# Wider record chunks (R = 8) in the edge sort, with even row one-hots moved to GpSimd and join and chunk steps rescheduled

A Trainium2 kernel in raw Bass, reviewed for correctness before it was run.

## The reference

~~~python
import numpy as np
import jax
import jax.numpy as jnp
def _softmax(x, axis=-1):
    return jax.nn.softmax(x, axis=axis)
def _gelu(x):
    return jax.nn.gelu(x, approximate=True)
def _silu(x):
    return jax.nn.silu(x)
def _sigmoid(x):
    return jax.nn.sigmoid(x)
def _layernorm(x, axis=-1, eps=1e-05):
    m = jnp.mean(x, axis=axis, keepdims=True)
    v = jnp.var(x, axis=axis, keepdims=True)
    return (x - m) / jnp.sqrt(v + eps)
def _scatter_add(tgt, idx, src, axis=0):
    return tgt.at[idx].add(src)
def _segment_sum(src, seg, n):
    return jax.ops.segment_sum(src, seg, n)
kernel_name = 'mk_gnn_preln_d1_gnn_r8_98e71b'
def setup_inputs(seed: int=0):
    np.random.seed(seed)
    _w = jnp.asarray
    def _rec_inputs():
        import jax
        import jax.numpy as jnp
        _gk = jax.random.key(seed)
        x = -0.0005121 + 1.001 * jax.random.normal(jax.random.fold_in(_gk, 1), (12500, 64), jnp.float32)
        _s = jax.random.randint(jax.random.fold_in(_gk, 2), (100000,), 0, 12500, jnp.int32)
        _d = jax.random.randint(jax.random.fold_in(_gk, 3), (100000,), 0, 12500, jnp.int32)
        _loop = jnp.arange(12500, dtype=jnp.int32)
        src = jnp.concatenate([_s, _d, _loop])
        dst = jnp.concatenate([_d, _s, _loop])
        _o = jnp.argsort(dst, stable=True)
        src = src[_o]
        dst = dst[_o]
        edge_weight1 = jax.random.uniform(jax.random.fold_in(_gk, 12), (212500, 1), jnp.float32, 0.0, 0.999999)
        return (x, src, dst, edge_weight1)
    x, src, dst, edge_weight1 = _rec_inputs()
    def _L0_gnn_setup():
        import jax, jax.numpy as jnp
        import numpy as np
        N_NODES = 6250
        N_EDGES = 100000
        NODE_NF = 64
        HIDDEN_NF = 128
        def _linear_params(key, fan_in, fan_out):
            kw, kb = jax.random.split(key)
            bound = 1.0 / np.sqrt(fan_in)
            W = jax.random.uniform(kw, (fan_in, fan_out), minval=-bound, maxval=bound, dtype=jnp.float32)
            b = jax.random.uniform(kb, (fan_out,), minval=-bound, maxval=bound, dtype=jnp.float32)
            return (W, b)
        key = jax.random.key(seed)
        ks = jax.random.split(key, 8)
        h = jax.random.normal(ks[0], (N_NODES, NODE_NF), dtype=jnp.float32)
        row = jax.random.randint(ks[1], (N_EDGES,), 0, N_NODES)
        col = jax.random.randint(ks[2], (N_EDGES,), 0, N_NODES)
        dist = jax.random.uniform(ks[3], (N_EDGES, 1), dtype=jnp.float32)
        eW1, eb1 = _linear_params(ks[4], 2 * NODE_NF + 1, HIDDEN_NF)
        eW2, eb2 = _linear_params(ks[5], HIDDEN_NF, HIDDEN_NF)
        nW1, nb1 = _linear_params(ks[6], HIDDEN_NF + NODE_NF, HIDDEN_NF)
        nW2, nb2 = _linear_params(ks[7], HIDDEN_NF, NODE_NF)
        return {'h': h, 'row': row, 'col': col, 'dist': dist, 'eW1': eW1, 'eb1': eb1, 'eW2': eW2, 'eb2': eb2, 'nW1': nW1, 'nb1': nb1, 'nW2': nW2, 'nb2': nb2}
    _L0_gnn_all = _L0_gnn_setup()
    _L0_gnn_in = {k: v for k, v in _L0_gnn_all.items() if k in ('eW1', 'eb1', 'eW2', 'eb2', 'nW1', 'nb1', 'nW2', 'nb2')}
    del _L0_gnn_all
    return {'x': x, 'src': src, 'dst': dst, 'edge_weight1': edge_weight1, 'L0_gnn_eW1': _L0_gnn_in['eW1'], 'L0_gnn_eb1': _L0_gnn_in['eb1'], 'L0_gnn_eW2': _L0_gnn_in['eW2'], 'L0_gnn_eb2': _L0_gnn_in['eb2'], 'L0_gnn_nW1': _L0_gnn_in['nW1'], 'L0_gnn_nb1': _L0_gnn_in['nb1'], 'L0_gnn_nW2': _L0_gnn_in['nW2'], 'L0_gnn_nb2': _L0_gnn_in['nb2']}
def reference(x, src, dst, edge_weight1, L0_gnn_eW1, L0_gnn_eb1, L0_gnn_eW2, L0_gnn_eb2, L0_gnn_nW1, L0_gnn_nb1, L0_gnn_nW2, L0_gnn_nb2):
    import jax
    import jax.numpy as jnp
    def _L0_gnn_ref(h, row, col, dist, eW1, eb1, eW2, eb2, nW1, nb1, nW2, nb2):
        import jax, jax.numpy as jnp
        import numpy as np
        N_NODES = 6250
        N_EDGES = 100000
        NODE_NF = 64
        HIDDEN_NF = 128
        def _linear_params(key, fan_in, fan_out):
            kw, kb = jax.random.split(key)
            bound = 1.0 / np.sqrt(fan_in)
            W = jax.random.uniform(kw, (fan_in, fan_out), minval=-bound, maxval=bound, dtype=jnp.float32)
            b = jax.random.uniform(kb, (fan_out,), minval=-bound, maxval=bound, dtype=jnp.float32)
            return (W, b)
        edge_in = jnp.concatenate([h[row], h[col], dist], axis=1)
        e = jax.nn.silu(edge_in @ eW1 + eb1)
        e = jax.nn.silu(e @ eW2 + eb2)
        agg = jax.ops.segment_sum(e, row, num_segments=h.shape[0])
        node_in = jnp.concatenate([h, agg], axis=1)
        out = jax.nn.silu(node_in @ nW1 + nb1) @ nW2 + nb2
        return out
    h = jnp.maximum(_layernorm(x, axis=-1), 0.0)
    x = x + _L0_gnn_ref(h, src, dst, edge_weight1, L0_gnn_eW1, L0_gnn_eb1, L0_gnn_eW2, L0_gnn_eb2, L0_gnn_nW1, L0_gnn_nb1, L0_gnn_nW2, L0_gnn_nb2)
    return x
_drawn_inputs = setup_inputs
def setup_inputs(seed=0):
    import zlib
    import numpy as np
    out = dict(_drawn_inputs(seed))
    spreads = {}
    factors = {'edge_weight1': 43.543, 'L0_gnn_eb1': 2.706, 'L0_gnn_nb1': 4.602}
    for name, (base, spread) in spreads.items():
        noise = np.random.default_rng([zlib.crc32(name.encode()), seed]).standard_normal(out[name].shape)
        drawn = base * np.exp(spread * noise) if base else spread * noise
        out[name] = jnp.asarray(drawn.astype(out[name].dtype))
    for name, factor in factors.items():
        out[name] = (out[name] * factor).astype(out[name].dtype)
    return out
~~~

## The kernel before

This version passed the check below.

Parts that the change does not touch are left out, as marked.

~~~python
import concourse.bass as bass
from concourse import mybir
from contextlib import ExitStack
N, NF, HF = 12500, 64, 128
E = 212500
P = 128
NB = (N + P - 1) // P
NPAD = NB * P
LAST = N - (NB - 1) * P
NBIN = NB + 1
C = 1664
LASTC = E - (P - 1) * C
GC = 4
SC = 32
NS = C // SC
LR = 2
R = 1 << LR
CHB = ((SC * P + NBIN * (R - 1)) // R + NBIN + P - 1) // P
CH = CHB * P
CW = CHB * R
U = 4
NG = 440
NT = NG * U
TRASH = NT * P // R
SIDE0 = TRASH + NS * CH
CPT = P // R
assert E // R + NB * CPT <= NT * CPT
NFC = N // 512
LASTF = (N - NFC * 512) // 4
assert NFC * 512 + 4 * LASTF == N and NG % 8 == 0
EPS = 1e-5
POSB = 13
ND = 24 - POSB
HC = SC // 2
# ... lines 35 to 37 left out
def gnn(nc, x, src, dst, ew, eW1, eb1, eW2, eb2, nW1, nb1, nW2, nb2, out):
    fp32, bf16, i32, fp16 = mybir.dt.float32, mybir.dt.bfloat16, mybir.dt.int32, mybir.dt.float16
    ALU, ACT, AX = mybir.AluOpType, mybir.ActivationFunctionType, mybir.AxisListType
    ds = bass.ds
    rec_d = nc.dram_tensor("rec_d", (SIDE0 + 4 * P, R * 4), fp32).ap()
    rows_d = rec_d[0:TRASH, :].rearrange("c (r w) -> (c r) w", w=4)
    q_d = nc.dram_tensor("q_d", (NPAD, HF), fp32).ap()
    hT_d = nc.dram_tensor("hT_d", (NF, NPAD + P), fp32).ap()
    u_d = nc.dram_tensor("u_d", (HF, NPAD), fp32).ap()
    with ExitStack() as ctx:
        def sb(name, shape, dt):
            return ctx.enter_context(nc.sbuf_tensor(name, shape, dt))
        def sem(name):
            return ctx.enter_context(nc.semaphore(name))
# ... lines 52 to 59 left out
        LD = sb("LD", [P, ND, P], bf16)
        Um = sb("Um", [P, P], bf16)
        NMI = sb("NMI", [P, P], bf16)
# ... lines 63 to 76 left out
        P3 = [P3all[:, q * NPAD:(q + 1) * NPAD] for q in range(3)]
        XA = P3all[:, 0:2 * NFC * 4 * NF].bitcast(fp32).rearrange("p (c f) -> p c f", f=4 * NF)
        UA = P3all[:, 2 * NFC * 4 * NF:2 * NFC * 4 * NF + 2 * NPAD].bitcast(fp32)
        BIG = sb("BIG", [P, NPAD], fp32)
        AGG = BIG
        def part(a, n):
            return BIG[:, a:a + n]
        VAL = part(0, 2 * C).rearrange("p (c w) -> p c w", w=2)
        SRC = part(2 * C, C).bitcast(i32)
        DST = part(3 * C, C).bitcast(i32)
        AO = [part(2 * C + k * GC * P, GC * P).rearrange("p (c a) -> p c a", a=P) for k in range(4)]
        o1 = 2 * C + 4 * GC * P
        BV = [part(o1 + k * 16 * CW, 16 * CW).rearrange("p (c v b) -> p c v b", v=2, b=CW) for k in range(2)]
        assert o1 + 32 * CW <= 4 * C
        o1 = 4 * C
        OHB = [part(o1 + k * 8 * CW, 8 * CW).rearrange("p (c b) -> p c b", b=CW) for k in range(2)]
        o1 += 16 * CW
        T32 = part(o1, C).bitcast(i32)
        AB = [part(o1 + k * GC * P, GC * P).rearrange("p (c a) -> p c a", a=P) for k in range(2)]
        o1 += 2 * GC * P
        OREC = o1
        REC = [part(o1 + k * CW * 4, CW * 4) for k in range(4)]
        o1 += 16 * CW
        HOT = SC * NBIN
        OHA = part(NPAD - HOT, HOT).bitcast(bf16)
        assert max(o1, 4 * C + 16 * CW + C) <= NPAD - HOT
        OHS = sb("OHS", [P, 2 * HOT], bf16)
        OH = [t.rearrange("p (u b r) -> p u b r", r=4, b=NBIN) for t in (OHA, OHS[:, :])]
        TWv = P3all[:, 0:2 * C].bitcast(fp32)
        BKN, LO = (P3all[:, a * C:(a + 1) * C] for a in (2, 3))
        NH = C // HC
        NQC = 4
        QC = C // NQC
        NF1 = NH // 8
        o1 = 4 * C
        HD = (NBIN + 15) // 16
        PLN = [P3all[:, o1 + j * (HD + 16) * QC:o1 + (j + 1) * (HD + 16) * QC] for j in range(2)]
        OA = [t[:, 0:HD * QC].rearrange("p (c h k) -> p c h k", h=HD, k=4) for t in PLN]
        OB = [t[:, HD * QC:].rearrange("p (l c) -> p l c", c=QC) for t in PLN]
# ... lines 116 to 121 left out
        SUMS = [scratch(4 * HD, 256).bitcast(fp16) for j in range(2)]
        CNT = scratch(HD, NH * 8).bitcast(fp16).rearrange("p (s l) -> p s l", l=16)
        SPREAD = scratch(HD, 8 * P).bitcast(fp16).rearrange("p (l b) -> p l b", b=P)
        PICK = scratch(4 * HD, 2 * HD).bitcast(fp16)[:, 0:4 * HD]
        BOFF = scratch(HD, P)
        Lf, DM = scratch(P, P), scratch(P, P)
        CN2 = scratch(P, NH).rearrange("p (s j) -> p s j", j=2)
        BT = sb("BT", [1, NT], i32)
        BK = sb("BK", [P, C], bf16)
        IO4 = sb("IO4", [P, NBIN, 4], bf16)
        GA = sb("GA", [P, 4 * U * HF], fp32)
# ... lines 133 to 138 left out
        DG = ga([P, 4 * NBIN], fp32)
# ... lines 140 to 148 left out
        SI = ga([P, NS], fp32)
        IDX = [ga([P, CHB], i32) for k in range(4)]
        cl = ga([P, 8], fp32)
        cli = ga([P, 1], i32)
        POS = [ga([P, 2 * SC], fp32) for k in range(2)]
        AF = [ga([P, 2 * SC], fp32) for k in range(2)]
        AFn = [ga([P, 2 * SC], fp32) for k in range(2)]
        BF = [ga([P, 2 * SC], fp32) for k in range(2)]
        PI = ga([P, 2 * SC], i32)
# ... lines 158 to 162 left out
        CB = 7
        NCH = NB // CB
        XC = [sb(f"XC{j}", [P, CB, NF], fp32) for j in range(2)]
        XM = sb("XM", [P, CB, NF], fp32)
        SQ = sb("SQ", [P, CB, NF], fp32)
        H = [sb(f"H{j}", [P, CB, NF], fp32) for j in range(2)]
# ... lines 169 to 171 left out
        HT = [sb(f"HT{j}", [NF, CB * P], fp32) for j in range(2)]
        QS = [sb(f"QS{j}", [P, CB, HF], fp32) for j in range(2)]
        RS = [sb(f"RS{j}", [P, HF], fp32) for j in range(2)]
        RB = [sb(f"RB{k}", [P, U, 4], fp32) for k in range(8)]
        IX = [sb(f"IX{k}", [P, U], i32) for k in range(8)]
        G = [GA[:, k * HF:(k + 1) * HF] for k in range(4 * U)]
        OHb = [OHS[:, k * 512:(k + 1) * 512].rearrange("p (u a) -> p u a", a=P) for k in range(4)]
        OHT = [OHS[:, 2048 + k * 512:2048 + (k + 1) * 512] for k in range(2)]
        ED = sb("ED", [P, 8 * 512], fp32)
        OHf = [ED[:, k * 512:(k + 1) * 512].rearrange("p (u a) -> p u a", a=P) for k in range(4)]
        E1 = [ED[:, (4 + k) * 512:(5 + k) * 512] for k in range(2)]
        E2 = [ED[:, (6 + k) * 512:(7 + k) * 512] for k in range(2)]
        F1 = E1 + E2
        IOJ = ED[:, 0:CH // 2].bitcast(fp16)
        IR = (NT + 15) // 16
        INI = ED[:, 3072:3072 + IR * 4]
        BV = BV + [ED[:, CH // 2:CH // 2 + 16 * CW].rearrange("p (c v b) -> p c v b", v=2, b=CW)]
        assert 16 * CW <= CH // 2
        DCI = ED[:, CH:CH + CHB]
        IOT = ED[:, 3584:3584 + NG]
        o1 = CH + CHB
        def ed(cols):
            nonlocal o1
            o1 += cols
            assert o1 <= 3072
            return ED[:, o1 - cols:o1]
        SIDE = [ed(R * 4) for k in range(4)]
        XI, SJ, S1, AIX = ed(NS + 1), ed(NS), ed(NS), ed(NS).bitcast(i32)
        ee3 = ed(NS * 3 // 2).bitcast(bf16).rearrange("p (s k) -> p s k", k=3)
        lT = ed(NS)
        MM = ed(CH // 2 + 1).bitcast(bf16)
        MT = ed(256).bitcast(bf16)
        RS = RS + [ed(HF)]
        banks = [ctx.enter_context(nc.psum_tensor(f"bk{i}", [P, 512], fp32)) for i in range(8)]
        TPb = [banks[k][:, :].bitcast(bf16)[:, 0:512] for k in range(2)]
        HU = HT[0][:, 0:P]
        US = QS[0][:, 0, :]
        XL = GA[:, 0:4 * NF]
        names = ("hl um uc us fa es sp bt pk oq sm cs rr hc fb cst io w ms ed edc o1 f1 cc lb tl tb df dq m mb o2 p2 tt lbb bi cm vw ps bv ab a1 so mm dd dr up rec a2 ai sd acc ix "
                 "xm sq h t1 ht pq p1 r1 p2c p3 qc fin htd qd ini scat0 scat1 scat2 scat3 "
                 "gt oh st ad tp z1 z2 ap oT of e1 e2 zero var rt hd fz fu fo fd outs one").split()
        s = {n: sem("s_" + n) for n in names}
        s_x = [sem(f"s_x{j}") for j in range(2)]
        s_hq = [sem(f"s_hq{j}") for j in range(2)]
        s_rec = [sem(f"s_rec{k}") for k in range(8)]
        s_g = [sem(f"s_g{k}") for k in range(4 * U)]
        QC3 = 3
        NQ = NFC // QC3 + 1
        assert NFC % QC3 == 0
        s_fx = [sem(f"s_fx{k}") for k in range(NQ)]
        s_fy = [sem(f"s_fy{k}") for k in range(NQ)]
        s_v = sem("s_v")
        NW = 12
# ... lines 225 to 229 left out
        NU = 2 * SC // GC
        NR = NS // 2 * NU
        OFF = 2 * NU + 2
        NSLOT = NR + NU
        def step(t):
            a = t - t % 2 * (NU + 1)
            i = a // (2 * NU) * 2 + t % 2
            return (i, a % (2 * NU) // 2) if a >= 0 and i < NS // 2 else None
        when = {x: n for n, x in enumerate(x for x in map(step, range(NSLOT)) if x)}
        def batch(b):
            return b // 8, b % 8 * 2
        LEAD = 2
        def lone(v):
            return v % 8 in (0, 2, 4)
        def node_steps(parts):
            at = {}
            for q in range(NCH):
                t0 = 24 + 30 * q
                for name, off, f in parts:
                    if off is None:
                        for b in range(CB):
                            at.setdefault(t0 + 12 + 3 * b + name, []).append((f, q, b))
                    else:
                        at.setdefault(t0 + off, []).append((f, q, None))
            return at
        full = (P - 1) * C
# ... lines 256 to 272 left out
        def _(e):
            e.wait_ge(s["ms"], 3)
            for t, a, sm in ((SRC, src, s["es"]), (DST, dst, s["ed"])):
                for r0, r1 in ((0, 112), (112, P - 1)):
                    e.dma_start(t[r0:r1, :], a[r0 * C:r1 * C].rearrange("(p c) -> p c", c=C)).then_inc(sm, 16)
                e.dma_start(t[P - 1:P, 0:LASTC], a[full:E].rearrange("(p c) -> p c", c=LASTC)).then_inc(sm, 16)
            e.wait_ge(s["ini"], 1)
            init_d = rec_d[0:16 * IR * P // R, :].rearrange("c (r w) -> (c r) w", w=4)
            for k in range(16):
                e.dma_start(init_d.rearrange("(a p r) w -> a p (r w)", a=16, p=P)[k], INI).then_inc(s["zero"], 16)
            for t, a in ((W1ab[:, 0, :], eW1[0:NF, :]), (W1ab[:, 1, :], eW1[NF:2 * NF, :]),
                         (c_bc[:, :], eW1[2 * NF:2 * NF + 1, :].broadcast_to([P, HF])),
# ... lines 285 to 289 left out
                e.dma_start(t, a).then_inc(s["w"], 16)
            def load_x(t, c0, nb, sm):
                rows = x[c0 * P:min(N, (c0 + nb) * P), :]
                k = rows.shape[0] // P
                e.dma_start(t[:, 0:k, :], rows[0:k * P, :].rearrange("(b p) f -> p b f", p=P)).then_inc(sm, 16)
                if k < nb:
                    e.dma_start(t[0:LAST, k, :], rows[k * P:, :]).then_inc(sm, 16)
            def load_next(q):
                ge(e, s["xm"], q - 1)
                if q == NCH - 1:
                    e.wait_ge(s["ms"], 4)
                load_x(XC[q % 2], q * CB, CB, s_x[q % 2])
            def side(q):
                e.wait_ge(s[f"scat{q % 4}"], 16 * CHB * (q // 4 + 1))
                e.wait_ge(s["acc"], 16 * max(1, q - 2))
                e.dma_start(SIDE[q % 4][0:NB, :], rec_d[SIDE0 + q % 4 * P:SIDE0 + q % 4 * P + NB, :])\
                 .then_inc(s["sd"], 16)
            load_next(0)
            for t in range(32, OFF + 8 * (NS + 2)):
# ... lines 309 to 317 left out
            for k in range(4):
                e.wait_ge(s[f"scat{k}"], 16 * CHB * (NS // 4))
            e.wait_ge(s["acc"], 16 * (NS + 1))
            rg = rows_d.rearrange("(g u p) w -> p g u w", p=P, u=U)
            def load_rec(i, k):
# ... lines 323 to 332 left out
            e.wait_ge(s["z1"], NG)
            e.wait_ge(s["us"], 16 * NB)
            def load_u(q):
                a, b = q * QC3 * 512, min(NPAD, (q + 1) * QC3 * 512)
# ... lines 337 to 354 left out
        def _(e):
            e.memset(SRC[:, LASTC:C], NB * P).then_inc(s["ms"], 1)
            e.memset(DST[:, LASTC:C], 0).then_inc(s["ms"], 1)
            e.memset(TWv[:, LASTC:C], 0.0).then_inc(s["ms"], 1)
            e.iota(iof[:, :], pattern=[[1, P]], base=0, channel_multiplier=0,
                   allow_small_or_imprecise_dtypes=True).then_inc(s["io"], 1)
            e.iota(pidx[:, :], pattern=[[0, 1]], base=0, channel_multiplier=1,
                   allow_small_or_imprecise_dtypes=True).then_inc(s["io"], 1)
            e.memset(ones[:, :], 1.0).then_inc(s["io"], 1)
            e.memset(onesf[:, :], 1.0).then_inc(s["io"], 1)
            e.memset(onef[:, :], 1.0).then_inc(s["io"], 1)
            iv = INI.rearrange("p (r w) -> p r w", w=4)
            e.memset(INI, 0).then_inc(s["cst"], 1)
            e.wait_ge(s["cst"], 1)
            e.iota(iv[:, :, 1:2], pattern=[[1, IR], [0, 1]], base=0, channel_multiplier=97,
                   allow_small_or_imprecise_dtypes=True).then_inc(s["ini"], 1)
            for t, pat, b0, cm in ((SI[:, :], [[CH, NS]], TRASH, 0), (DCI, [[P, CHB]], 0, 1),
                                   (SJ, [[0, NS // 4], [P, 4]], SIDE0, 1), (IOT, [[1, NG]], 0, 0), (IOJ, [[1, CH]], 0, 0), (IO4[:, :, :], [[1, NBIN], [0, 4]], 0, 0)):
                e.iota(t, pattern=pat, base=b0, channel_multiplier=cm,
                       allow_small_or_imprecise_dtypes=True).then_inc(s["io"], 1)
            e.wait_ge(s["zero"], 16 * 16)
            def scatter(q, c):
                if c == 0:
                    e.wait_ge(s["rec"], q + 1)
                    if q >= 4:
                        e.wait_ge(s["sd"], 16 * (q - 3))
                else:
                    e.wait_ge(s["a1"], min(NR, 8 * q + 11 + c))
                e.indirect_dma_start(rec_d, bass.IndirectOffsetOnAxis(ap=IDX[q % 4][:, c:c + 1], axis=0),
                                     REC[q % 4][:, c * R * 4:(c + 1) * R * 4], None).then_inc(s[f"scat{q % 4}"], 16)
            def clear():
                e.wait_ge(s["ai"], 1)
                e.indirect_dma_start(rec_d, bass.IndirectOffsetOnAxis(ap=AIX[0:NB, 0:1], axis=0),
                                     SIDE[0][0:NB, :], None).then_inc(s["acc"], 16)
            def join(q):
                e.wait_ge(s["sd"], 16 * (q + 1))
                e.wait_ge(s["acc"], 16 * (q + 1))
                e.indirect_dma_start(rec_d, bass.IndirectOffsetOnAxis(ap=AIX[0:NB, q:q + 1], axis=0),
                                     SIDE[q % 4][0:NB, :], None, compute_op=ALU.add).then_inc(s["acc"], 16)
            for v in range(8 * (NS + 2) + 2):
                if v == 0:
                    clear()
                if v % 8 == 1 and v >= 25:
                    join(v // 8 - 3)
                for q, c in ((v // 8 - 1, v % 8 - 4), (v // 8 - 2, v % 8 + 4)):
                    if 0 <= q < NS and 0 <= c < CHB:
                        scatter(q, c)
            e.wait_ge(s_hq[0], 32 * (NCH // 2))
            e.wait_ge(s_hq[1], 32 * (NCH // 2) + 16)
            def gather(i, k):
                g = i * 8 + k
                for u in range(U):
                    if u == 0:
                        ge(e, s["z1"], g - 3)
                        e.wait_ge(s["ix"], g + 1)
                        e.sem_inc(s["gt"], 1)
                    e.indirect_dma_start(G[k % 4 * U + u], None, q_d,
# ... lines 412 to 419 left out
        def _(e):
# ... lines 421 to 425 left out
            def mark(ins):
                own[0] += 1
                ins.then_inc(s_v, 1)
                return own[0]
            e.wait_ge(s["io"], 5)
            link(e.tensor_scalar(identf[:, :], iof[:, :], pidx[:, :], None, ALU.is_equal))
            link(e.tensor_scalar(cl[:, 0:1], pidx[:, :], -4.0, None, ALU.add))
            link(e.tensor_scalar(PICK, iof[0:4 * HD, 0:4 * HD], cl[0:4 * HD, 0:1], None, ALU.is_equal))
            e.tensor_tensor(PICK, identf[0:4 * HD, 0:4 * HD], PICK, ALU.subtract).then_inc(s["pk"], 1)
            e.tensor_scalar(iob[:, :], iof[:, :], 1.0, None, ALU.add)
            e.tensor_scalar(identb[:, :], iof[:, :], pidx[:, :], None, ALU.is_equal)
# ... lines 437 to 439 left out
            for k in range(ND):
                ins = e.scalar_tensor_tensor(out=LD[:, k, :], in0=identf[:, :], scalar=float(1 << (POSB + k)),
                                             in1=Ls[:, :], op0=ALU.mult, op1=ALU.add)
            ins.then_inc(s["cm"], 1)
            e.wait_ge(s["es"], 48)
            for q in range(NQC):
                cs = slice(q * QC, (q + 1) * QC)
# ... lines 447 to 454 left out
                for b in range(16):
                    ins = e.tensor_scalar(OB[q % 2][:, b, :], LO[:, cs], float(b), None, ALU.is_equal)
                ins.then_inc(s["o1"], 1)
            link(e.tensor_scalar(cl[:, 7:8], pidx[:, :], -16.0, None, ALU.mult))
            link(e.tensor_scalar(BOFF, iof[0:HD, :], cl[0:HD, 7:8], None, ALU.add))
# ... lines 460 to 496 left out
            link(e.scalar_tensor_tensor(out=lT, in0=XI[:, 0:NS], scalar=-float(R), in1=gA[1][:, :],
                                        op0=ALU.mult, op1=ALU.add))
            e.wait_ge(s["lb"], 1)
            link(e.tensor_copy(lbT[:, :], banks[3][:, 0:NS]))
            lb2 = lbR[:, :].rearrange("p (s j) -> p s j", j=2)
# ... lines 502 to 504 left out
            e.sem_inc(s["dq"], 1)
            e.wait_ge(s["ed"], 48)
            link(e.tensor_scalar(T32, SRC, P - 1, 14, ALU.bitwise_and, ALU.logical_shift_left))
            link(e.tensor_tensor(T32, T32, DST, ALU.add))
# ... lines 509 to 514 left out
            def addresses():
                e.wait_ge(s["tb"], 1)
                link(e.tensor_copy(cl[:, 5:6], banks[4][:, 0:1]))
                link(e.tensor_tensor(cl[:, 6:7], cl[:, 5:6], cl[:, 4:5], ALU.add))
                link(e.tensor_scalar(cl[:, 5:6], cl[:, 5:6], float(CPT), None, ALU.mult))
                link(e.tensor_scalar(dd[:, :], XI[:, 0:NS], cl[:, 5:6], None, ALU.add))
                e.tensor_copy(AIX, dd[:, :]).then_inc(s["ai"], 1)
                link(e.tensor_tensor(dd[:, :], dd[:, :], lbT[:, :], ALU.subtract))
                link(e.tensor_scalar(dd[:, :], dd[:, :], cl[:, 1:2], None, ALU.mult))
# ... lines 524 to 531 left out
            def differences():
                e.wait_ge(s["df"], 2)
                link(e.tensor_tensor(dd[:, :], banks[3][:, 0:NS], S1, ALU.subtract))
                for d, t3 in ((dd[:, :], dd3), (S1, ee3)):
# ... lines 536 to 539 left out
            def ranks(i, u):
                e.wait_ge(s["p2"], when[i, u] + 1)
                e.tensor_reduce(POS[i % 2].rearrange("p (r u) -> p r u", u=NU)[:, :, u],
                                banks[i % 2][:, 0:4 * NBIN].rearrange("p (b r) -> p r b", r=4),
                                axis=AX.X, op=ALU.max).then_inc(s["tt"], 1)
            def places(i):
                k = i % 2
                e.wait_ge(s["tt"], when[i, NU - 1] + 1)
                link(e.tensor_copy(PI[:, :], POS[k][:, :]))
                e.tensor_scalar(i1[:, :], PI[:, :], LR, P - 1, ALU.arith_shift_right, ALU.bitwise_and)
# ... lines 550 to 553 left out
                e.tensor_scalar(AFn[k][:, :], i1[:, :], -1.0, None, ALU.mult)
                e.tensor_tensor(BF[k][:, :], i2[:, :], i3[:, :], ALU.add).then_inc(s["ps"], 1)
            def colhot(m):
                k, o = m // (NU // 2) % 2, m % (NU // 2) * 8
                e.wait_ge(s["ps"], m // (NU // 2) + 1)
                link_m[m] = mark(e.tensor_tensor(
                    OHB[m % 2], iof[:, 0:CW].rearrange("p (a w) -> p a w", a=1).broadcast_to([P, 8, CW]),
                    BF[k][:, o:o + 8].rearrange("p (c w) -> p c w", w=1).broadcast_to([P, 8, CW]), ALU.is_equal))
            def colval(m):
                e.wait_ge(s_v, link_m[m])
                e.wait_ge(s["vw"], 1)
                ge(e, s["so"], 2 * (m - 2))
                c = 8 * m
                e.tensor_tensor(BV[m % 3], OHB[m % 2].rearrange("p c (v b) -> p c v b", v=1).broadcast_to([P, 8, 2, CW]),
                                VAL[:, c:c + 8, :].rearrange("p c (v b) -> p c v b", b=1).broadcast_to([P, 8, 2, CW]),
                                ALU.mult).then_inc(s["bv"], 1)
            def rowhot(v):
                e.wait_ge(s["ps"], v // NU + 1)
                ge(e, s["so"], v - 3)
                o = v % NU * GC
                e.tensor_scalar(AO[v % 4][:, 0, :], iof[:, :], AF[v // NU % 2][:, o:o + 1], None, ALU.is_equal)\
                 .then_inc(s["a2"], 1)
            def reached(q):
                ge(e, s["dd"], q)
                e.tensor_scalar(MM[0:NBIN, 2:CH + 2], IOJ[0:NBIN, :], lbT[0:NBIN, q:q + 1], None, ALU.is_ge)\
                 .then_inc(s["mm"], 1)
            def records(q):
                k = q % 4
                if q >= 4:
                    e.wait_ge(s[f"scat{k}"], 16 * CHB * (q // 4))
                rec = REC[k].rearrange("p (b w) -> p b w", w=4)
                z = banks[2 + q % 2]
                e.wait_ge(s["so"], 8 * (q + 1))
                m1 = mark(e.tensor_copy(pki[:, :], z[:, 0:CW]))
                e.wait_ge(s["dd"], q + 1)
                m0 = mark(e.tensor_reduce(dsum[:, :], banks[4][:, 0:3 * CHB].rearrange("p (m k) -> p m k", k=3),
                                          axis=AX.X, op=ALU.add))
                e.tensor_copy(rec[:, :, 2:3], z[:, CW:2 * CW].rearrange("p (b w) -> p b w", w=1))\
                 .then_inc(s["up"], 1)
                e.wait_ge(s_v, m1)
                m2 = mark(e.tensor_single_scalar(shi[:, :], pki[:, :], 14, op=ALU.arith_shift_right))
                marks[q] = m0, m2
            def indexed(q):
# ... lines 597 to 600 left out
                e.scalar_tensor_tensor(out=IDX[k][:, :], in0=dsum[:, :], scalar=1.0, in1=DCI,
                                       op0=ALU.mult, op1=ALU.add).then_inc(s["dr"], 1)
                e.wait_ge(s_v, m2)
                e.scalar_tensor_tensor(out=rec[:, :, 1:2], in0=shi[:, :].rearrange("p (b w) -> p b w", w=1),
                                       scalar=-16384.0, in1=pki[:, :].rearrange("p (b w) -> p b w", w=1),
                                       op0=ALU.mult, op1=ALU.add)
                e.tensor_copy(rec[:, :, 0:1], shi[:, :].rearrange("p (b w) -> p b w", w=1)).then_inc(s["rec"], 1)
            def tile_blocks(k, half):
                if half == 0:
# ... lines 610 to 613 left out
                else:
                    e.wait_ge(s["mb"], k + 1)
                    link(e.tensor_scalar(BT[0:1, k * NG:(k + 1) * NG], banks[0][0:1, 0:NG],
                                         float(NB - 1), float(HF), ALU.min, ALU.mult))
# ... lines 618 to 620 left out
            def norm1(q, _):
                X = XC[q % 2]
# ... lines 623 to 628 left out
                if q == NCH - 3:
                    e.memset(X[:, CB - 1, :], 0.0).then_inc(s["ms"], 1)
                link(e.tensor_tensor(SQ[:, :, :], XM[:, :, :], XM[:, :, :], ALU.mult))
                link(e.tensor_reduce(st[:, 2, :], SQ[:, :, :], axis=AX.X, op=ALU.add))
# ... lines 633 to 639 left out
            def rest1(q, b):
                B = q * CB + b
                e.wait_ge(s["qc"], B + 1)
                o = HF * B
                e.tensor_tensor(RS[B % 3][:, :], banks[5 + B % 2][:, 0:HF], P3[0][:, o:o + HF],
                                ALU.subtract).then_inc(s["r1"], 1)
            def rest2(q, b):
                B = q * CB + b
                o = HF * B
                e.wait_ge(s["p2c"], B + 1)
                e.tensor_tensor(P3[2][:, o:o + HF], RS[B % 3][:, :],
                                P3[1][:, o:o + HF], ALU.subtract).then_inc(s["p3"], 1)
            node = node_steps(((0, 0, norm1), (0, 4, norm2), (4, None, rest1), (8, None, rest2)))
            link_m, marks = {}, {}
            for t in range(NR + OFF + 4):
                v = t - OFF
                if t < NSLOT and step(t):
                    ranks(*step(t))
                if t == 0:
                    block_tiles()
                elif t == 2:
                    addresses()
                elif t == 4:
                    differences()
                if t % 2 == 0 and t // 2 + LEAD < 4 * NS:
                    onehot(t // 2 + LEAD)
                if t < NSLOT and step(t) and step(t)[1] == NU - 1:
                    places(step(t)[0])
                if v >= -2 and v % 2 == 0 and v + 2 < NR:
                    colval(v // 2 + 1)
                if -1 <= v < NR - 1 and lone(v + 1):
                    rowhot(v + 1)
                if v >= -3 and v % 2 == 1 and v + 3 < NR:
                    colhot((v + 3) // 2)
                if v >= 8 and v % 8 == 2:
                    records(v // 8 - 1)
                if v >= 8 and v % 8 == 3:
                    indexed(v // 8 - 1)
                if 0 <= v < NR and v % 8 == 1:
                    reached(v // 8)
                if NSLOT < t <= NSLOT + 12 and (t - NSLOT - 1) % 3 < 2:
                    tile_blocks((t - NSLOT - 1) // 3, (t - NSLOT - 1) % 3)
                for f, q, b in node.get(t, ()):
                    f(q, b)
# ... lines 684 to 722 left out
            def indices(k, n):
                e.wait_ge(s_rec[k], n * 16 + 16)
                e.tensor_copy(IX[k][:, :], RB[k][:, :, 1]).then_inc(s["ix"], 1)
            for k in range(6):
                indices(k, 0)
# ... lines 728 to 765 left out
            def finish(c):
                t, rows = chunk(c)
                e.wait_ge(s["fu"], c + 1)
                e.wait_ge(s["fb"], c // QC3 + 1)
                e.tensor_tensor(t, banks[4 + c % 3][0:rows, 0:4 * NF], t, ALU.add).then_inc(s["fo"], 1)
            for c in range(NFC + 3):
# ... lines 772 to 778 left out
        def _(e):
            e.wait_ge(s["io"], 5)
            def warm():
                e.matmul(banks[7][:, :], ones[:, :],
# ... lines 783 to 786 left out
            def tally(h):
                q, f = h // (NH // NQC), h // 8
                if h % (NH // NQC) == 0:
                    e.wait_ge(s["o1"], q + 1)
                if h % 8 == 0:
                    ge(e, s["sm"], f - 5)
# ... lines 793 to 798 left out
                if h % 8 == 7:
                    last.then_inc(s["f1"], 1)
                elif h % (NH // NQC) == NH // NQC - 1:
                    last.then_inc(s["oq"], 1)
            def pick(f):
                e.wait_ge(s["sm"], f + 1)
                ge(e, s["cs"], f - 1)
                v = SUMS[f % 2].rearrange("p (a j) -> p a j", j=4)
                for j in range(4):
                    last = e.matmul(banks[4 - f % 2 * 2][0:HD, 0:P], PICK.rearrange("p (h j) -> p j h", j=4)[:, j, :], v[:, :, j],
                                    start=(j == 0), stop=(j == 3))
                last.then_inc(s["rr"], 1)
            e.wait_ge(s["pk"], 1)
            for h in range(NH):
                tally(h)
                if h % 8 == 7 and h > 8:
                    pick(h // 8 - 1)
            pick(NF1 - 1)
            e.wait_ge(s["cs"], NF1)
            e.wait_ge(s["sp"], 1)
            for l in range(16):
                last = e.matmul(banks[2][:, 0:NH], SPREAD[:, l, :], CNT[:, :, l], start=(l == 0), stop=(l == 15))
            last.then_inc(s["hc"], 1)
            e.wait_ge(s["cc"], 1)
            e.matmul(banks[3][:, 0:NS], Lf[:, :], ccT[:, :], start=True, stop=True).then_inc(s["lb"], 1)
            e.wait_ge(s["cm"], 1)
            def ladder(i, u):
                z = banks[i % 2][:, 0:4 * NBIN]
                oh = OH[i % 2].rearrange("p u b r -> p u (b r)")
                e.wait_ge(s["o2"], 8 * i + u // 2 + 1)
                if u or i >= 2:
                    e.wait_ge(s["tt"], when[(i, u - 1) if u else (i - 2, NU - 1)] + 1)
                if u == 0:
                    e.wait_ge(s["lbb"], 4 * i + 4)
                    e.matmul(z, onesf[:, :], DG[:, :],
                             start=True, stop=False, skip_group_check=True).then_inc(s["bi"], 1)
                else:
                    if u >= ND:
                        e.matmul(z, NMI[:, :], oh[:, u - 1, :], start=False, stop=False, skip_group_check=True)
                    e.matmul(z, Um[:, :], oh[:, u - 1, :], start=False, stop=False, skip_group_check=True)
                e.matmul(z, LD[:, min(u, ND - 1), :], oh[:, u, :], start=False, stop=(u == NU - 1), skip_group_check=True)\
                 .then_inc(s["p2"], 1)
            def place(v):
                q = v // 8
                if v % 8 == 0:
                    ge(e, s["up"], q - 1)
                e.wait_ge(s["bv"], v // 2 + 1)
                if lone(v):
                    e.wait_ge(s["a2"], v // 8 * 3 + v % 8 // 2 + 1)
                e.wait_ge(s["a1"], v + 1)
                for k in range(GC):
                    last = e.matmul(banks[2 + q % 2][:, 0:2 * CW], AO[v % 4][:, k, :],
                                    BV[v // 2 % 3][:, v % 2 * GC + k, :, :].rearrange("p v b -> p (v b)"),
                                    start=(v % 8 == 0 and k == 0), stop=(v % 8 == 7 and k == GC - 1))
                last.then_inc(s["so"], 1)
            def chunks(q, half):
                if half == 0:
                    e.wait_ge(s["mm"], q + 1)
                    ge(e, s["dr"], q)
                for m in range(half * (CHB // 2), CHB if half else CHB // 2):
                    z = banks[4][:, 3 * m:3 * m + 3]
# ... lines 860 to 862 left out
                if half:
                    last.then_inc(s["dd"], 1)
            def flip(q, hb):
                if hb == 0:
# ... lines 867 to 876 left out
            def pq(q, b):
                B = q * CB + b
# ... lines 879 to 884 left out
            for t in range(NR + OFF + 4):
# ... lines 886 to 888 left out
                if t == 1:
                    e.wait_ge(s["tl"], 1)
                    e.matmul(banks[4][:, 0:1], Lf[:, :], cl[:, 4:5], start=True, stop=True).then_inc(s["tb"], 1)
                if t < OFF and step(t):
                    warm()
                    if t <= NU:
                        warm()
                if t == 3:
                    e.wait_ge(s["df"], 1)
                    e.matmul(banks[3][:, 0:NS], DM[:, :], dl[:, :], start=True, stop=True).then_inc(s["df"], 1)
                if 0 <= v - 2 < NR:
                    place(v - 2)
                    warm()
                    if t >= NSLOT:
                        warm()
                        warm()
                if 0 <= v < NR and v % 8 in (4, 5):
                    chunks(v // 8, v % 8 - 4)
                if NSLOT < t <= NSLOT + 12 and (t - NSLOT - 1) % 3 == 0:
                    k = (t - NSLOT - 1) // 3
                    e.wait_ge(s["m"], k + 1)
                    e.matmul(banks[0][0:1, 0:NG], ones[0:NB, 0:1],
                             MT[0:NB, 0:NG],
                             start=True, stop=True).then_inc(s["mb"], 1)
                for f, q, b in node.get(t, ()):
                    f(q, b)
            def mA(g, k):
                e.wait_ge(s["oh"], g + 1)
                ge(e, s["oT"], g - 1)
                tp = TPb[k % 2]
# ... lines 919 to 951 left out
            e.wait_ge(s["qc"], NB)
            e.wait_ge(s["bt"], 4)
            def node_part(i):
                e.wait_ge(s["hl"], i * 16 + 16)
                ge(e, s["uc"], i)
                e.matmul(banks[0][:, 256:256 + P], nW1a[:, :], HU, start=True, stop=True).then_inc(s["um"], 1)
            for k in range(4):
                if k == 2:
                    e.wait_ge(s["uc"], 1)
                mA(k, k)
                if k >= 2:
# ... lines 963 to 968 left out
            for lo, hi in ((1, NB), (NB, NG // 4)):
                with e.Fori(lo, hi) as i:
                    for k in range(4):
                        g = i * 4 + k
                        if k == 2 and hi == NB:
                            e.wait_ge(s["uc"], i + 1)
                        mA(g, k)
                        mD(i * 4 + (k - 2), (k - 2) % 4)
# ... lines 977 to 1009 left out
        def _(e):
# ... lines 1011 to 1055 left out
            def split1(q, b):
                B = q * CB + b
# ... lines 1058 to 1062 left out
            def split2(q, b):
                B = q * CB + b
# ... lines 1065 to 1142 left out
_INS = ["x", "src", "dst", "edge_weight1", "L0_gnn_eW1", "L0_gnn_eb1", "L0_gnn_eW2", "L0_gnn_eb2",
        "L0_gnn_nW1", "L0_gnn_nb1", "L0_gnn_nW2", "L0_gnn_nb2"]
def kernel(**inputs):
# ... lines 1146 to 1151 left out
    for name in _INS:
        a = _np.ascontiguousarray(inputs[name])
        arrays[f"in_{name}"] = a
        args.append(nc.dram_tensor(f"in_{name}", a.shape, _mybir.dt.from_np(a.dtype), kind="ExternalInput").ap())
    out = nc.dram_tensor("out_0", (N, NF), _mybir.dt.float32, kind="ExternalOutput").ap()
# ... lines 1157 to 1159 left out
~~~

## The change

The edge sort writes records to DRAM in chunks of R. Raising `LR` to 3 cuts the scatters per superchunk from ten to six. The time freed on the GpSimd queue is used to build row one-hot 0 of every even step there, which relieves VectorE and ScalarE. The larger `BV` buffers move into spare `ED` columns, and the joins and the `chunks` matmuls move to later steps so that their inputs are ready without stalls.

~~~diff
--- before.py
+++ after.py
@@ -12,9 +12,9 @@
 LASTC = E - (P - 1) * C
 GC = 4
 SC = 32
 NS = C // SC
-LR = 2
+LR = 3
 R = 1 << LR
 CHB = ((SC * P + NBIN * (R - 1)) // R + NBIN + P - 1) // P
 CH = CHB * P
 CW = CHB * R
@@ -85,10 +85,10 @@
         SRC = part(2 * C, C).bitcast(i32)
         DST = part(3 * C, C).bitcast(i32)
         AO = [part(2 * C + k * GC * P, GC * P).rearrange("p (c a) -> p c a", a=P) for k in range(4)]
         o1 = 2 * C + 4 * GC * P
-        BV = [part(o1 + k * 16 * CW, 16 * CW).rearrange("p (c v b) -> p c v b", v=2, b=CW) for k in range(2)]
-        assert o1 + 32 * CW <= 4 * C
+        BV = [part(o1, 16 * CW)]
+        assert o1 + 16 * CW <= 4 * C
         o1 = 4 * C
         OHB = [part(o1 + k * 8 * CW, 8 * CW).rearrange("p (c b) -> p c b", b=CW) for k in range(2)]
         o1 += 16 * CW
         T32 = part(o1, C).bitcast(i32)
@@ -184,31 +184,31 @@
         F1 = E1 + E2
         IOJ = ED[:, 0:CH // 2].bitcast(fp16)
         IR = (NT + 15) // 16
         INI = ED[:, 3072:3072 + IR * 4]
-        BV = BV + [ED[:, CH // 2:CH // 2 + 16 * CW].rearrange("p (c v b) -> p c v b", v=2, b=CW)]
-        assert 16 * CW <= CH // 2
         DCI = ED[:, CH:CH + CHB]
         IOT = ED[:, 3584:3584 + NG]
         o1 = CH + CHB
         def ed(cols):
             nonlocal o1
             o1 += cols
-            assert o1 <= 3072
+            assert o1 <= 2816
             return ED[:, o1 - cols:o1]
         SIDE = [ed(R * 4) for k in range(4)]
         XI, SJ, S1, AIX = ed(NS + 1), ed(NS), ed(NS), ed(NS).bitcast(i32)
         ee3 = ed(NS * 3 // 2).bitcast(bf16).rearrange("p (s k) -> p s k", k=3)
         lT = ed(NS)
         MM = ed(CH // 2 + 1).bitcast(bf16)
         MT = ed(256).bitcast(bf16)
         RS = RS + [ed(HF)]
+        BV = BV + [ed(16 * CW), ED[:, 2816:2816 + 16 * CW]]
+        BV = [t.rearrange("p (c v b) -> p c v b", v=2, b=CW) for t in BV]
         banks = [ctx.enter_context(nc.psum_tensor(f"bk{i}", [P, 512], fp32)) for i in range(8)]
         TPb = [banks[k][:, :].bitcast(bf16)[:, 0:512] for k in range(2)]
         HU = HT[0][:, 0:P]
         US = QS[0][:, 0, :]
         XL = GA[:, 0:4 * NF]
-        names = ("hl um uc us fa es sp bt pk oq sm cs rr hc fb cst io w ms ed edc o1 f1 cc lb tl tb df dq m mb o2 p2 tt lbb bi cm vw ps bv ab a1 so mm dd dr up rec a2 ai sd acc ix "
+        names = ("hl um uc us fa es sp bt pk oq sm cs rr hc fb cst io w ms ed edc o1 f1 cc lb tl tb df dq m mb o2 p2 tt lbb bi cm vw ps bv ab a1 so mm dd dr up rec a0 ai sd acc ix "
                  "xm sq h t1 ht pq p1 r1 p2c p3 qc fin htd qd ini scat0 scat1 scat2 scat3 "
                  "gt oh st ad tp z1 z2 ap oT of e1 e2 zero var rt hd fz fu fo fd outs one").split()
         s = {n: sem("s_" + n) for n in names}
         s_x = [sem(f"s_x{j}") for j in range(2)]
@@ -239,9 +239,9 @@
         def batch(b):
             return b // 8, b % 8 * 2
         LEAD = 2
         def lone(v):
-            return v % 8 in (0, 2, 4)
+            return v % 2 == 0
         def node_steps(parts):
             at = {}
             for q in range(NCH):
                 t0 = 24 + 30 * q
@@ -372,8 +372,14 @@
                                    (SJ, [[0, NS // 4], [P, 4]], SIDE0, 1), (IOT, [[1, NG]], 0, 0), (IOJ, [[1, CH]], 0, 0), (IO4[:, :, :], [[1, NBIN], [0, 4]], 0, 0)):
                 e.iota(t, pattern=pat, base=b0, channel_multiplier=cm,
                        allow_small_or_imprecise_dtypes=True).then_inc(s["io"], 1)
             e.wait_ge(s["zero"], 16 * 16)
+            def rowhot(v):
+                e.wait_ge(s["ps"], v // NU + 1)
+                ge(e, s["so"], v - 3)
+                o = v % NU * GC
+                e.tensor_scalar(AO[v % 4][:, 0, :], iof[:, :], AF[v // NU % 2][:, o:o + 1], None, ALU.is_equal)\
+                 .then_inc(s["a0"], 1)
             def scatter(q, c):
                 if c == 0:
                     e.wait_ge(s["rec"], q + 1)
                     if q >= 4:
@@ -390,12 +396,14 @@
                 e.wait_ge(s["sd"], 16 * (q + 1))
                 e.wait_ge(s["acc"], 16 * (q + 1))
                 e.indirect_dma_start(rec_d, bass.IndirectOffsetOnAxis(ap=AIX[0:NB, q:q + 1], axis=0),
                                      SIDE[q % 4][0:NB, :], None, compute_op=ALU.add).then_inc(s["acc"], 16)
-            for v in range(8 * (NS + 2) + 2):
+            for v in range(-1, 8 * (NS + 2) + 4):
+                if v + 1 < NR and lone(v + 1):
+                    rowhot(v + 1)
                 if v == 0:
                     clear()
-                if v % 8 == 1 and v >= 25:
+                if v % 8 == 3 and v >= 27:
                     join(v // 8 - 3)
                 for q, c in ((v // 8 - 1, v % 8 - 4), (v // 8 - 2, v % 8 + 4)):
                     if 0 <= q < NS and 0 <= c < CHB:
                         scatter(q, c)
@@ -566,14 +574,8 @@
                 c = 8 * m
                 e.tensor_tensor(BV[m % 3], OHB[m % 2].rearrange("p c (v b) -> p c v b", v=1).broadcast_to([P, 8, 2, CW]),
                                 VAL[:, c:c + 8, :].rearrange("p c (v b) -> p c v b", b=1).broadcast_to([P, 8, 2, CW]),
                                 ALU.mult).then_inc(s["bv"], 1)
-            def rowhot(v):
-                e.wait_ge(s["ps"], v // NU + 1)
-                ge(e, s["so"], v - 3)
-                o = v % NU * GC
-                e.tensor_scalar(AO[v % 4][:, 0, :], iof[:, :], AF[v // NU % 2][:, o:o + 1], None, ALU.is_equal)\
-                 .then_inc(s["a2"], 1)
             def reached(q):
                 ge(e, s["dd"], q)
                 e.tensor_scalar(MM[0:NBIN, 2:CH + 2], IOJ[0:NBIN, :], lbT[0:NBIN, q:q + 1], None, ALU.is_ge)\
                  .then_inc(s["mm"], 1)
@@ -650,8 +652,9 @@
                 e.tensor_tensor(P3[2][:, o:o + HF], RS[B % 3][:, :],
                                 P3[1][:, o:o + HF], ALU.subtract).then_inc(s["p3"], 1)
             node = node_steps(((0, 0, norm1), (0, 4, norm2), (4, None, rest1), (8, None, rest2)))
             link_m, marks = {}, {}
+            e.wait_ge(s["zero"], 16 * 16)
             for t in range(NR + OFF + 4):
                 v = t - OFF
                 if t < NSLOT and step(t):
                     ranks(*step(t))
@@ -666,10 +669,8 @@
                 if t < NSLOT and step(t) and step(t)[1] == NU - 1:
                     places(step(t)[0])
                 if v >= -2 and v % 2 == 0 and v + 2 < NR:
                     colval(v // 2 + 1)
-                if -1 <= v < NR - 1 and lone(v + 1):
-                    rowhot(v + 1)
                 if v >= -3 and v % 2 == 1 and v + 3 < NR:
                     colhot((v + 3) // 2)
                 if v >= 8 and v % 8 == 2:
                     records(v // 8 - 1)
@@ -843,9 +844,9 @@
                 if v % 8 == 0:
                     ge(e, s["up"], q - 1)
                 e.wait_ge(s["bv"], v // 2 + 1)
                 if lone(v):
-                    e.wait_ge(s["a2"], v // 8 * 3 + v % 8 // 2 + 1)
+                    e.wait_ge(s["a0"], v // 2 + 1)
                 e.wait_ge(s["a1"], v + 1)
                 for k in range(GC):
                     last = e.matmul(banks[2 + q % 2][:, 0:2 * CW], AO[v % 4][:, k, :],
                                     BV[v // 2 % 3][:, v % 2 * GC + k, :, :].rearrange("p v b -> p (v b)"),
@@ -901,10 +902,10 @@
                     warm()
                     if t >= NSLOT:
                         warm()
                         warm()
-                if 0 <= v < NR and v % 8 in (4, 5):
-                    chunks(v // 8, v % 8 - 4)
+                if 0 <= v < NR and v % 8 >= 6:
+                    chunks(v // 8, v % 8 - 6)
                 if NSLOT < t <= NSLOT + 12 and (t - NSLOT - 1) % 3 == 0:
                     k = (t - NSLOT - 1) // 3
                     e.wait_ge(s["m"], k + 1)
                     e.matmul(banks[0][0:1, 0:NG], ones[0:NB, 0:1],
~~~

## The check

The check is the build for the chip, then a run in the instruction-level simulator with its race detector on. The run must end, and the outputs must be finite and agree with the reference within bounds. The ways it can end:

A. it passes
B. a data race: two accesses to the same memory (SBUF, PSUM or DRAM) that nothing orders, a PSUM bank conflict among them
C. a semaphore race: a wait that different increments can meet, or an increment or clear that is not ordered with a wait and can change what the wait sees
D. deadlock or hang: instructions wait on each other for ever, whether the build finds the cycle, the simulator stops, or the run times out
E. NaN or inf turns up in an output or on the way
F. wrong values: finite, but they differ from the reference by more than the check allows
G. a read of memory that was never written or still holds another tile's data, or an access out of bounds
H. the build refuses the kernel: no space, an operand or instruction that the hardware rules do not allow, or a check of the builder such as low-precision accumulation
I. the chip stops the program with an error

## The review, before the run

**Sizes.** With LR=3: R=8, CHB=6, CH=768, CW=48, CPT=16, TRASH=28160 and SIDE0=68096. The tile assert holds, 26562+1568=28130 against 28160. A superchunk needs at most 598+99=697 chunks, which fits 768. Positions stay below 6144, under 2^13, and IOJ up to 767 is exact in fp16.

**BIG.** `AO` ends at 5376 and `BV[0]` at 6144, below 4C=6656. `OHB` ends at 7424, `AB` at 8448 and `REC` at 9216, below 9376. `REC[3]` now runs past T32's end (9088). Its unused fourth column then depends on an initialisation not shown.

**ED.** `ed()` ends at 2778, within 2816. `BV[2]` is 2816:3584, which covers INI (3072:3512) and stops at IOT. The new VectorE wait `e.wait_ge(s["zero"], 16 * 16)` orders the INI reads before it. Overlaps with OHf, E1 and E2 belong to the later edge phase.

**rowhot on GpSimd.**
- Counts: v=-1..413 gives 208 `a0` increments, and `place` waits `v // 2 + 1`. They match.
- The AO slot is protected by `ge(e, s["so"], v - 3)`, that is, place(v-4) is done.
- `iof` is ordered through `io`, VectorE and `ps`.
- AF reuse: places(i+2) runs at v of about 16i+28. By then colval has waited so≥16i+24, and place(16i+14) itself waited for `a0`. Safe.
- Progress: rowhot(v+1) comes before the join and scatter of its step, and needs place(v-3) and its `ps` count. No cycle found.

**chunks at v%8 = 6, 7.** `mm`, `dr` and `dd` still order MM and bank 4. Both halves cover m=0..2 and 3..5. The last one is at v=415, below NR.

**Scatter and join counts.** c=0..3 run at 8q+12..15 and c=4,5 at 8q+16,17. join(51) is at v=435, inside the new range. The SP total for `acc`, 16·53, is right.

**The `sd` semaphore.** This is the place that deserves the least trust. All side loads share one semaphore. `side(q)` waits for its own `scat` count and for an old `acc` count. It never waits for the previous side load. join(q) waits `s["sd"] >= 16 * (q + 1)`.

Before, join(q) ran at v=8q+25, ahead of that step's scatters, while scatter(q+1, 5..9) ran at 8q+25..29. side(q+1) needs all of scatter(q+1). It could therefore not be issued until join(q) had passed its `sd` wait. That order kept only one relevant load in flight.

Now scatter(q+1, 5), the last one, is at v=8q+25 and join(q) is at v=8q+27. All six scatters of q+1 are queued before the join's wait. SP may issue side(q) and then side(q+1) while neither has completed.

The other waits do not close this:
- side(q+1) needs acc≥16·max(1, q-1), which reaches join(q-3).
- The preceding GpSimd join, join(q-1) at 8q+19, proves only sd≥16q.
- rowhot(8q+28) is issued before join(q), so PE and VectorE progress does not imply it either.

For q=3, join(3) waits sd≥64. side(4) may be issued once scatter(4) lands, and its increments can stand in for missing increments of side(3). The Trainium skill's DMA page says one queue does not complete in FIFO order and calls for one semaphore per in-flight slot. For a 98-row load it gives 14 engines, with the other two increments posted at once.

Other parts of the kernel follow that discipline: four `scat`, eight `s_rec`, and one `s_fx` per load. `sd` was safe only through the old issue order. A consequent unordered read of `SIDE[q % 4]` by the join is possible, but the ambiguous wait is the more direct finding. Unshown SP lines could hold another wait, though none appears in `side`.

Chances: A 0.15, B 0.09, C 0.64, D 0.04, E 0.01, F 0.02, G 0.02, H 0.02, I 0.01.

Forecast: C.

## The result

The version failed with a semaphore race.

~~~text
SemaphoreRace: Pool (I-589) waits for semaphore $150 s_sd >= 16, which can be met by SP (I-91) (incremented it to 16) and also by SP (I-100) (incremented it to 32): on hardware the wait may pass after either.
~~~

## The repair

A later version passed the same check. Against the failing version:

~~~diff
--- before.py
+++ after.py
@@ -201,19 +201,19 @@
         MT = ed(256).bitcast(bf16)
         RS = RS + [ed(HF)]
         BV = BV + [ed(16 * CW), ED[:, 2816:2816 + 16 * CW]]
         BV = [t.rearrange("p (c v b) -> p c v b", v=2, b=CW) for t in BV]
         banks = [ctx.enter_context(nc.psum_tensor(f"bk{i}", [P, 512], fp32)) for i in range(8)]
         TPb = [banks[k][:, :].bitcast(bf16)[:, 0:512] for k in range(2)]
         HU = HT[0][:, 0:P]
         US = QS[0][:, 0, :]
         XL = GA[:, 0:4 * NF]
-        names = ("hl um uc us fa es sp bt pk oq sm cs rr hc fb cst io w ms ed edc o1 f1 cc lb tl tb df dq m mb o2 p2 tt lbb bi cm vw ps bv ab a1 so mm dd dr up rec a0 ai sd acc ix "
+        names = ("hl um uc us fa es sp bt pk oq sm cs rr hc fb cst io w ms ed edc o1 f1 cc lb tl tb df dq m mb o2 p2 tt lbb bi cm vw ps bv ab a1 so mm dd dr up rec a0 ai sd0 sd1 sd2 sd3 acc ix "
                  "xm sq h t1 ht pq p1 r1 p2c p3 qc fin htd qd ini scat0 scat1 scat2 scat3 "
                  "gt oh st ad tp z1 z2 ap oT of e1 e2 zero var rt hd fz fu fo fd outs one").split()
         s = {n: sem("s_" + n) for n in names}
         s_x = [sem(f"s_x{j}") for j in range(2)]
         s_hq = [sem(f"s_hq{j}") for j in range(2)]
         s_rec = [sem(f"s_rec{k}") for k in range(8)]
         s_g = [sem(f"s_g{k}") for k in range(4 * U)]
         QC3 = 3
         NQ = NFC // QC3 + 1
@@ -297,19 +297,19 @@
             def load_next(q):
                 ge(e, s["xm"], q - 1)
                 if q == NCH - 1:
                     e.wait_ge(s["ms"], 4)
                 load_x(XC[q % 2], q * CB, CB, s_x[q % 2])
             def side(q):
                 e.wait_ge(s[f"scat{q % 4}"], 16 * CHB * (q // 4 + 1))
                 e.wait_ge(s["acc"], 16 * max(1, q - 2))
                 e.dma_start(SIDE[q % 4][0:NB, :], rec_d[SIDE0 + q % 4 * P:SIDE0 + q % 4 * P + NB, :])\
-                 .then_inc(s["sd"], 16)
+                 .then_inc(s[f"sd{q % 4}"], 16)
             load_next(0)
             for t in range(32, OFF + 8 * (NS + 2)):
                 q = (t - 32) // 30
                 if (t - 32) % 30 == 0 and q <= NCH:
                     if q + 1 < NCH:
                         load_next(q + 1)
                     if q:
                         stage_out(e, q - 1)
                 q = (t - OFF - 23) // 8
@@ -377,29 +377,29 @@
                 e.wait_ge(s["ps"], v // NU + 1)
                 ge(e, s["so"], v - 3)
                 o = v % NU * GC
                 e.tensor_scalar(AO[v % 4][:, 0, :], iof[:, :], AF[v // NU % 2][:, o:o + 1], None, ALU.is_equal)\
                  .then_inc(s["a0"], 1)
             def scatter(q, c):
                 if c == 0:
                     e.wait_ge(s["rec"], q + 1)
                     if q >= 4:
-                        e.wait_ge(s["sd"], 16 * (q - 3))
+                        e.wait_ge(s[f"sd{q % 4}"], 16 * (q // 4))
                 else:
                     e.wait_ge(s["a1"], min(NR, 8 * q + 11 + c))
                 e.indirect_dma_start(rec_d, bass.IndirectOffsetOnAxis(ap=IDX[q % 4][:, c:c + 1], axis=0),
                                      REC[q % 4][:, c * R * 4:(c + 1) * R * 4], None).then_inc(s[f"scat{q % 4}"], 16)
             def clear():
                 e.wait_ge(s["ai"], 1)
                 e.indirect_dma_start(rec_d, bass.IndirectOffsetOnAxis(ap=AIX[0:NB, 0:1], axis=0),
                                      SIDE[0][0:NB, :], None).then_inc(s["acc"], 16)
             def join(q):
-                e.wait_ge(s["sd"], 16 * (q + 1))
+                e.wait_ge(s[f"sd{q % 4}"], 16 * (q // 4 + 1))
                 e.wait_ge(s["acc"], 16 * (q + 1))
                 e.indirect_dma_start(rec_d, bass.IndirectOffsetOnAxis(ap=AIX[0:NB, q:q + 1], axis=0),
                                      SIDE[q % 4][0:NB, :], None, compute_op=ALU.add).then_inc(s["acc"], 16)
             for v in range(-1, 8 * (NS + 2) + 4):
                 if v + 1 < NR and lone(v + 1):
                     rowhot(v + 1)
                 if v == 0:
                     clear()
                 if v % 8 == 3 and v >= 27:
~~~

## Why

**The fault.** Every side load reports on one semaphore: `side(q)` ends in `.then_inc(s["sd"], 16)`. `join(q)` waits `e.wait_ge(s["sd"], 16 * (q + 1))` and takes it to mean that loads 0 to q have landed. The count says that only if load q+1 cannot add to `sd` until either loads 0 to q have landed or the wait has passed. The change removed the order that guaranteed this.

**Positions in the GpSimd stream.** In the loop over `v`, scatter (q, c) is issued at v = 8q+12+c.

| | CHB | last scatter of q+1 | join(q) |
|---|---|---|---|
| before | 10 | 8q+29 | 8q+25 |
| after | 6 | 8q+25 | 8q+27 |

`side(q+1)` waits for all scatters of q+1: `e.wait_ge(s[f"scat{q % 4}"], 16 * CHB * (q // 4 + 1))`. Before the change, join(q) stood ahead of some of those scatters in the same in-order stream. Load q+1 therefore could not start until join(q) had passed its wait.

After the change, all six scatters stand ahead of join(q). SP may issue load q+1 while GpSimd has not yet passed the wait.

By this count it takes both edits. With six scatters and the join still at 8q+25, the join precedes the last scatter in the same trip. With ten scatters and the join at 8q+27, scatters 7 to 9 still follow it. Neither mix was run.

**The message.** For q = 0, join(0) is at v = 27 and waits for 16. The scatters of superchunk 1 are at v = 20 to 25. `side(0)` and `side(1)` both ask only `e.wait_ge(s["acc"], 16 * max(1, q - 2))`, which is 16 and comes from `clear()`. No printed line makes the second load wait for the first load's completion or for join(0). The two increments bring `sd` to 16 and to 32, and either can meet a wait for 16. That is what the tool names.

The threshold 16 also occurs in `scatter(4, 0)`, through `16 * (q - 3)`. It is at v = 44, after joins 0 to 2, and it held that place before the change too. So join(0) is the likely waiter, but the number I-589 was not counted out.

**The repair.** It gives each of the four side slots its own semaphore.
- `side(q)` increments `s[f"sd{q % 4}"]`.
- `join(q)` waits `16 * (q // 4 + 1)` on it, the value after loads q, q-4 and so on.
- `scatter(q, 0)` waits `16 * (q // 4)`, the value after load q-4.
- The `names` line replaces `sd` with the four semaphores.

Load q+1 now writes a different semaphore. The next load on the same one is q+4. It waits for `acc` of at least 16·(q+2), which is reached only when join(q) has completed. It also needs the scatters of q+4, which start at v = 8q+44, after join(q).

Each wait therefore has one load that can meet it. This is a cure: the wait now identifies the load whose bytes the join reads. Every line of the repair belongs to it. The new schedule, with its shorter scatter train and later join, is kept.

**Not settled.** The run stopped at the semaphore finding. It does not show whether two side loads overlapped in time, or whether a join read bytes that had not landed.

## On a chip

The fault can do harm on a chip: the increments of load q+1 can fill the count while load q is still partly in flight, so the join may add stale bytes of `SIDE[q % 4]` into `rec_d`. This rests on the Trainium skill's DMA page, which measured stale data when two DMAs in flight shared one semaphore. No run shown here tells how often it would happen in this kernel.

## The review in hindsight

The review was right in letter and in place. The deciding step was to compute positions in the GpSimd stream before and after the change: "All six scatters of q+1 are queued before the join's wait." It then tried other waits that might have held load q+1 back, found that `acc` reaches only join(q-3), and said that SP lines not shown could hold another.

Two points could be sharper. The worked example used q = 3, although the ambiguity already exists at q = 0. There `16 * max(1, q - 2)` asks both first loads only for the `clear()`, and the tool reported the threshold 16. The review also did not separate the two edits. By the same counts, neither the smaller `CHB` nor the later join would have broken the order alone.

## What to carry to other kernels

When several DMAs in flight share one counting semaphore and a wait counts only some of them, find what keeps the next DMA from starting until either the counted ones have landed or the current wait has passed. If that is only issue order in another engine's stream, recompute the positions whenever a trip count or a step offset changes. Two edits that are each harmless can remove the order together. One semaphore per buffer slot narrows the question to the next load of that slot: check that the slot's own reuse wait holds that load until either the earlier load has landed or every wait on the earlier count has passed.
